# A change to a kernel

A Trainium2 kernel in raw Bass. Each change is traced through the code before it is run; then its result is given, and at the end why.

## The inputs

From the reference program:

~~~python
kernel_name = 'mk_adj_preln_d4_adj_r2_3ebd68'
~~~

The reference program's inputs, by name, type and shape:

~~~text
x: float32 [128, 64, 256]
adj: float32 [64, 64]
L0_gnn_Wq: float32 [256, 256]
L0_gnn_bq: float32 [256]
L0_gnn_Wk: float32 [256, 256]
L0_gnn_bk: float32 [256]
L0_gnn_Wv: float32 [256, 256]
L0_gnn_bv: float32 [256]
L0_gnn_Wo: float32 [256, 256]
L0_gnn_bo: float32 [256]
L1_gnn_w_qkv: float32 [256, 768]
L1_gnn_w_proj: float32 [256, 256]
L1_gnn_b_proj: float32 [256]
L1_gnn_ln_gamma: float32 [256]
L1_gnn_ln_beta: float32 [256]
L2_gnn_W: float32 [256, 256]
L2_gnn_a: float32 [512, 1]
L2_gnn_beta: float32 [1]
L3_gnn_w3_w: float32 [256, 512]
L3_gnn_w3_b: float32 [256]
L3_gnn_u3_w: float32 [256, 256]
L3_gnn_u3_b: float32 [256]
L3_gnn_w4_w: float32 [256, 512]
L3_gnn_w4_b: float32 [256]
L3_gnn_w5_w: float32 [256, 512]
L3_gnn_w5_b: float32 [256]
L3_gnn_u5_w: float32 [256, 256]
L3_gnn_u5_b: float32 [256]
~~~

## The kernel

This version passes the check below. Parts that the changes do not touch are left out, as marked.

~~~python
import concourse.bass as bass
from concourse import mybir
from contextlib import ExitStack
import numpy as np
F32 = mybir.dt.float32
F32R = mybir.dt.float32r
ALU = mybir.AluOpType
ACT = mybir.ActivationFunctionType
AX = mybir.AxisListType
B, N, D = 128, 64, 256
HEADS = 8
HD = D // HEADS
P = 128
EPS = 1e-5
ALPHA = 0.2
TILES = B * N // P
CT = 4
CW = CT * P
CHUNKS = TILES // CT
FT = D // P
BANK = 512
STEPS = 3
MASKED = -3e38
def wait(eng, sem, count):
    if not isinstance(count, int) or count > 0:
        eng.wait_ge(sem, count)
def wait_apart(eng, sem, count):
    if not isinstance(count, int):
        eng.wait_ge(sem, 1)
    eng.wait_ge(sem, count)
class Phase(ExitStack):
    def __init__(self, nc):
        super().__init__()
        self.handles = []
        self.callback(self.clear, nc)
    def semaphore(self, nc, name):
        self.handles.append(nc.alloc_semaphore(name))
        return self.handles[-1]
    def clear(self, nc):
        nc.clear_and_free_semaphores(self.handles)
        nc.all_engine_barrier()
def f32(ap):
    return ap.bitcast(F32)
class Parts:
    def __init__(self, ctx, nc, name, shape):
        self.hi = ctx.enter_context(nc.sbuf_tensor(name + "_hi", shape, F32R))
        self.lo = ctx.enter_context(nc.sbuf_tensor(name + "_lo", shape, F32R))
def product(pe, out, stationary, moving, begins=True, ends=True):
    terms = []
    for s, m in zip(stationary, moving):
        terms += [(s[0], m[0]), (s[0], m[1]), (s[1], m[0])]
    for n, (s, m) in enumerate(terms):
        last = pe.matmul(out, s, m, start=(begins and n == 0),
                         stop=(ends and n == len(terms) - 1))
    return last
def pair(parts, *index):
    return parts.hi[index], parts.lo[index]
def spread_rows(ap, times):
    return ap.rearrange("(a n) -> a n", a=1).to_broadcast([times, ap.shape[0]])
def load_columns(ap):
    return ap.rearrange("(f p) -> p f", p=P)
def attention_phase(nc, x, ident, psum, layers, first_load, later):
    scores, ring = psum
    R = P // HD
    T = 2 * CHUNKS
    SCALE = float(np.float32(1.0) / np.sqrt(np.float32(HD)))
    with Phase(nc) as ctx:
        def sb(name, shape, dt=F32):
            return ctx.enter_context(nc.sbuf_tensor(f"at_{name}", shape, dt))
        def sem(name):
            return ctx.semaphore(nc, f"at_{name}")
# ... lines 72 to 151 left out
        X_CUTS = [0, 1, 3, CHUNKS]
# ... lines 153 to 157 left out
        def exists(c):
            return not isinstance(c, int) or 0 <= c < T
        def layer_of(c, lay):
            return c // CHUNKS if isinstance(c, int) else lay
        def in_first(c, lay):
            return exists(c) and layer_of(c, lay) == 0
        def in_second(c, lay):
            return exists(c) and layer_of(c, lay) == 1
        def x_of(c, lay, t, width):
            return x[:, bass.ds((c - layer_of(c, lay) * CHUNKS) * CT + t, width), :]
# ... lines 168 to 180 left out
        with nc.Block() as block:
            @block.sync
            def _(sp):
# ... lines 184 to 195 left out
                for n, name in enumerate(names):
                    sp.dma_start(stage[:, n, :, :], w1["w" + name]).then_inc(w1_loaded, 16)
                later.load(sp)
            @block.gpsimd
            def _(pool):
# ... lines 201 to 203 left out
                def norms(i, par, lay):
                    of_x, of_o = exists(i + 2), in_second(i - 3, lay)
                    if not (of_x or of_o):
                        return
                    cols = slice(0 if of_x else CT, 2 * CT if of_o else CT)
                    k = i + 2
                    if of_x:
# ... lines 211 to 225 left out
                def shift(i, par, r):
                    pool.wait_ge(s_max, i * R + r + 1)
                    sr = s[:, par, r, :, :, :].rearrange("p t m k -> p (t m) k")
                    pool.tensor_tensor(sr, sr, mx[:, r, :].unsqueeze(2).to_broadcast([P, CT * 2, N]),
                                       ALU.subtract).then_inc(s_shifted, 1)
                def normalise(i, par, r):
                    pool.wait_ge(p_rtotal, i * R + r + 1)
                    sr = s[:, par, r, :, :, :].rearrange("p t m k -> p (t m) k")
                    pool.tensor_tensor(sr, sr, rtotal[:, r, :].unsqueeze(2).to_broadcast([P, CT * 2, N]),
                                       ALU.mult).then_inc(p_ready, 1)
# ... lines 236 to 277 left out
            def _(act):
                def normalise(i, par, lay):
                    act.wait_ge(rstd_ready, i + 3)
                    if exists(i + 1):
                        wait(act, xT_ready, (i + 2) * FT)
                    for t in range(CT):
                        last = act.activation(hn[:, t:t + 1, :], x_of(i + 2, lay, t, 1), ACT.Relu,
                                              bias=shift_by[:, par, t:t + 1], scale=rstd[:, par, t:t + 1])
                    last.then_inc(hn_ready, 1)
                def split_high(c):
                    for f in range(FT):
                        act.wait_ge(xT_ready, c * FT + f + 1)
                        act.activation(hT.hi[:, f, :], ring[:, f, :], ACT.Copy).then_inc(hT_hi_ready, 1)
                def copy_projection(c, n, dst, lay):
                    for m in range(FT):
                        act.wait_ge(qk_ready, c * 2 * FT + n * FT + m + 1)
                        bank = ring[:, (2 + m) if n == 0 else m, :]
                        if layer_of(c, lay) == 0:
                            ins = act.activation(dst[:, m, :], bank, ACT.Identity, bias=col_bias[:, n, m:m + 1])
                        else:
                            ins = act.activation(dst[:, m, :], bank, ACT.Copy)
                        ins.then_inc(qk_copied, 1)
                def exponential(i, par, r):
                    act.wait_ge(s_shifted, i * R + r + 1)
                    act.activation(s[:, par, r, :, :, :], s[:, par, r, :, :, :], ACT.Exp).then_inc(p_exp, 1)
                def copy_v(c, vpar):
                    for g in range(2):
                        act.wait_ge(v_ready, c * 2 + g + 1)
                        act.activation(v[:, vpar, 2 * g:2 * g + 2, :],
                                       ring[:, 2 + g, :].rearrange("p (t c) -> p t c", t=2),
                                       ACT.Copy).then_inc(v_copied, 1)
                def body(i, par, lay):
                    if exists(i - 1):
                        for r in range(R):
                            act.wait_ge(pT_ready, (i - 1) * R + r + 1)
                            act.activation(pT[:, r, :, :].rearrange("p t q -> p (t q)"), ring[:, r, :],
                                           ACT.Copy).then_inc(pT_copied, 1)
                    if exists(i + 1):
                        split_high(i + 1)
# ... lines 317 to 330 left out
                    if exists(i - 1):
                        for g in range(2):
                            act.wait_ge(oT_ready, (i - 1) * 2 + g + 1)
                            act.activation(
                                oT.hi[:].rearrange("p m (t g q) -> p g t m q", t=CT, g=2)[:, g],
                                ring[:, g, :].rearrange("p (t m q) -> p t m q", t=CT, m=FT),
                                ACT.Copy).then_inc(oT_hi_ready, 1)
                    if exists(i):
                        exponential(i, par, R - 1)
# ... lines 340 to 348 left out
                    if isinstance(i, int) and i == -1:
                        act.wait_ge(w_loaded[3], 16)
                        act.activation(parts[0]["o"].hi[:], stage[:, 3, :, :], ACT.Copy).then_inc(w_hi_ready, 1)
                        act.activation(bv_rows[:], col_bias[:, 2, :].unsqueeze(2).to_broadcast([P, FT, P]), ACT.Copy)\
                            .then_inc(bv_spread, 1)
                    if isinstance(i, int) and i == CHUNKS - 3:
                        act.wait_ge(w1_loaded, 16 * len(names))
                        for n in range(len(names)):
                            act.activation(parts[1][names[n]].hi[:], stage[:, n, :, :], ACT.Copy)\
                                .then_inc(w_hi_ready, 1)
                for n in range(3):
                    if n == 1:
                        normalise(-2, 0, 0)
                    act.wait_ge(w_loaded[n], 16)
                    act.activation(parts[0][names[n]].hi[:], stage[:, n, :, :], ACT.Copy).then_inc(w_hi_ready, 1)
                iterations(act, body, 3)
            @block.vector
            def _(dve):
                def carry(sm, count):
                    dve.wait_ge(sm, count)
                    dve.memset(carrier[:], 0.0)
# ... lines 370 to 382 left out
                def o_norm_stats(c, d, op):
                    for t in range(CT):
                        last = dve.bn_stats(stats[:, CT + t, :], o[:, op, t, :])
                    last.then_inc(o_bn, 1)
                    dve.wait_ge(rstd_ready, c + 5)
                    carry(o_bn, d + 1)
                    for t in range(CT):
                        last = dve.bn_aggr(mean_var[:, CT + t, :], stats[:, CT + t, :])
                    last.then_inc(o_stats_ready, 1)
                def split_low(l, which):
                    for n in which:
                        dve.wait_ge(w_hi_ready, l * len(names) + n + 1)
                        dve.tensor_tensor(parts[l][names[n]].lo[:], stage[:, n, :, :], f32(parts[l][names[n]].hi[:]),
                                          ALU.subtract).then_inc(w_lo_ready, 1)
                def sr(par, r):
                    return s[:, par, r, :, :, :].rearrange("p t m k -> p (t m) k")
                def mask_and_max(i, par, r, lay):
                    dve.wait_ge(s_ready, i + 1)
                    dve.scalar_tensor_tensor(
                        sr(par, r), scores[:, r, :].rearrange("p (a k) -> p a k", k=N), SCALE,
                        masks[layer_of(i, lay)][:].unsqueeze(1).to_broadcast([P, CT * 2, N]),
                        ALU.mult, ALU.add).then_inc(s_masked, 1)
                    dve.wait_ge(s_masked, i * R + r + 1)
                    dve.reduce_max(mx[:, r, :], sr(par, r), AX.X).then_inc(s_max, 1)
                def sums(i, par, r):
                    dve.wait_ge(p_exp, i * R + r + 1)
                    dve.reduce_sum(total[:, r, :], sr(par, r), AX.X).then_inc(p_total, 1)
                    dve.wait_ge(p_total, i * R + r + 1)
                    dve.reciprocal(rtotal[:, r, :], total[:, r, :]).then_inc(p_rtotal, 1)
                def take_out(c, g, op, lay):
                    dve.wait_ge(out_ready, c * 2 + g + 1)
                    ob = ring[:, 2 + g, :].rearrange("p (t c) -> p t c", t=2)
                    if layer_of(c, lay) == 0:
                        xc = x_of(c, lay, 2 * g, 2)
                        dve.tensor_tensor(xc, xc, ob, ALU.add).then_inc(x_done, 1)
                    else:
                        dve.tensor_tensor(o[:, op, 2 * g:2 * g + 2, :], ob,
                                          out_bias[1][:].unsqueeze(1).to_broadcast([P, 2, D]),
                                          ALU.add).then_inc(x_done, 1)
                def body(i, par, lay):
# ... lines 423 to 427 left out
                    if exists(i + 1):
                        for f in range(FT):
                            dve.wait_ge(hT_hi_ready, (i + 1) * FT + f + 1)
                            dve.tensor_tensor(hT.lo[:, f, :], ring[:, f, :], f32(hT.hi[:, f, :]),
                                              ALU.subtract).then_inc(hT_lo_ready, 1)
                    if exists(i):
# ... lines 434 to 446 left out
                    if exists(i - 1):
                        c = i - 1
                        for g in range(2):
                            dve.wait_ge(oT_hi_ready, c * 2 + g + 1)
                            dve.tensor_tensor(
                                oT.lo[:].rearrange("p m (t g q) -> p g t m q", t=CT, g=2)[:, g],
                                ring[:, g, :].rearrange("p (t m q) -> p t m q", t=CT, m=FT),
                                f32(oT.hi[:]).rearrange("p m (t g q) -> p g t m q", t=CT, g=2)[:, g],
                                ALU.subtract).then_inc(oT_lo_ready, 1)
                    if exists(i):
# ... lines 457 to 489 left out
            def _(pe):
                def columns(parts_, m):
                    return [pair(parts_, slice(None), k, slice(m * P, (m + 1) * P)) for k in range(FT)]
                hT_moving = [pair(hT, slice(None), k, slice(None)) for k in range(FT)]
                def scores_of(i):
                    for t in range(CT):
                        for g in range(2):
                            tok = slice(t * P + g * N, t * P + (g + 1) * N)
                            for m in range(2):
                                for r in range(R):
                                    rows = slice(r * HD, (r + 1) * HD)
                                    last = pe.matmul(
                                        scores[m * N:(m + 1) * N, r, (2 * t + g) * N:(2 * t + g + 1) * N],
                                        qT[rows, m, tok], kT[rows, m, tok], start=True, stop=True)
                    last.then_inc(s_ready, 1)
                def rows_product(stationary, weight, bank, g, signal, hT_split=None):
                    for t in (2 * g, 2 * g + 1):
                        if hT_split is not None and t % 2 == 1:
                            pe.wait_ge(hT_lo_ready, hT_split)
                        stat = [pair(stationary, slice(None), k, slice(t * P, (t + 1) * P)) for k in range(FT)]
                        mov = [pair(weight, slice(None), k, slice(None)) for k in range(FT)]
                        last = product(pe, ring[:, bank, (t % 2) * D:(t % 2 + 1) * D], stat, mov)
                    last.then_inc(signal, 1)
                def body(i, par, lay):
# ... lines 514 to 555 left out
                    if exists(i - 1):
# ... lines 557 to 560 left out
                        for t in range(CT):
                            for m in range(FT):
                                for r in range(R):
                                    for g in range(2):
                                        rows = slice(g * N, (g + 1) * N)
                                        last = pe.matmul(
                                            ring[r * HD:(r + 1) * HD, g, (t * FT + m) * N:(t * FT + m + 1) * N],
                                            v[rows, 1 - par, t, m * P + r * HD:m * P + (r + 1) * HD],
                                            pT[rows, r, t, m * N:(m + 1) * N], start=True, stop=True)
                                        if t == CT - 1 and m == FT - 1 and r == R - 1:
                                            last.then_inc(oT_ready, 1)
                    if exists(i + 1):
                        c = i + 1
                        own = parts[layer_of(c, lay)]
                        for n, name in enumerate(("q", "k")):
                            if isinstance(i, int) and i == -1:
# ... lines 577 to 581 left out
                            for m in range(FT):
# ... lines 583 to 586 left out
                                if n == 1 and exists(i - 1):
                                    pe.wait_ge(oT_lo_ready, (i - 1) * 2 + m + 1)
                                product(pe, ring[:, (2 + m) if n == 0 else m, :], columns(own[name], m), hT_moving)\
                                    .then_inc(qk_ready, 1)
                        if isinstance(i, int) and i == -1:
                            pe.wait_ge(w_lo_ready, 3)
                        for g in range(2):
                            pe.wait_ge(qk_copied, c * 2 * FT + g + 1)
                            rows_product(hT, own["v"], 2 + g, g, v_ready)
                    if isinstance(i, int) and i == 0:
                        pe.wait_ge(w_loaded[3], 16)
# ... lines 598 to 604 left out
class LaterWeights:
    def __init__(self, nc, ctx, a):
        def sb(name, shape):
            return ctx.enter_context(nc.sbuf_tensor(f"later_{name}", shape, F32))
# ... lines 609 to 614 left out
        self.w_loaded = ctx.enter_context(nc.semaphore("later_w_loaded"))
        self.b_loaded = ctx.enter_context(nc.semaphore("later_b_loaded"))
        self.ext_loaded = ctx.enter_context(nc.semaphore("later_ext_loaded"))
# ... lines 618 to 632 left out
def graph_and_recurrence_phase(nc, x, ident, psum, a, weights, out):
    high, ring = psum
    GROUPS = CHUNKS // 2
    HALVES = 2 * STEPS
    WX = D + 2
    with Phase(nc) as ctx:
        def sb(name, shape, dt=F32):
            return ctx.enter_context(nc.sbuf_tensor(f"gr_{name}", shape, dt))
        def sem(name):
            return ctx.semaphore(nc, f"gr_{name}")
        class Norm:
            def __init__(self, tag):
                self.stats = sb(f"{tag}_stats", [P, CT, 6])
                self.mean_var = sb(f"{tag}_mean_var", [P, CT, 2])
                self.var_eps = sb(f"{tag}_var_eps", [P, CT])
                self.minus_mean = sb(f"{tag}_minus_mean", [P, CT])
                self.rstd = sb(f"{tag}_rstd", [P, 2, CT])
                self.shift_by = sb(f"{tag}_shift_by", [P, 2, CT])
                self.bn_done = sem(f"{tag}_bn_done")
                self.stats_ready = sem(f"{tag}_stats_ready")
                self.steps = sem(f"{tag}_norm_steps")
                self.ready = sem(f"{tag}_norm_ready")
                self.hn_ready = sem(f"{tag}_hn_ready")
# ... lines 656 to 679 left out
        bias_half = sb("bias_half", [P, 2, FT])
        adjT = sb("adjT", [P, P])
        h0 = [sb(f"h0_{q}", [P, FT, CW]) for q in "ab"]
        hp = [Parts(ctx, nc, f"gr_hp_{q}", [P, FT, CW]) for q in "ab"]
        agg = Parts(ctx, nc, "gr_agg", [P, FT, CW])
        hu = sb("hu", [P, FT, CW])
        r = sb("r", [P, FT, CW])
# ... lines 687 to 730 left out
        tok_ready = sem("tok_ready")
        tok_copied = sem("tok_copied")
        hu_ready = sem("hu_ready")
        hu_copied = sem("hu_copied")
        agg_ready = sem("agg_ready")
        agg_hi_ready = sem("agg_hi_ready")
        agg_lo_ready = sem("agg_lo_ready")
        r_ready = sem("r_ready")
        r_added = sem("r_added")
        r_done = sem("r_done")
        z_ready = sem("z_ready")
        z_added = sem("z_added")
        z_done = sem("z_done")
        rh_done = sem("rh_done")
# ... lines 745 to 758 left out
        class Half:
            def __init__(self, g, k):
# ... lines 761 to 782 left out
                self.left_before = group * 2 - 1 if self.k == 1 and not (fixed and group == 0) else None
                self.later = group * (HALVES - 2) + self.k
                self.before_step = STEPS - 1 if self.k == 0 else (self.k - 1) // 2
                even, odd = group * 2 + 2, group * 2 + 3
# ... lines 787 to 794 left out
            def h_before(self):
                return h0[self.other] if self.before_step == 0 else h[self.other]
        def halves(eng, body):
            for k in range(HALVES + 1):
                body(Half(0, k))
            with eng.Fori(1, GROUPS - 2) as g:
                for k in range(1, HALVES + 1):
                    body(Half(g, k))
            for g in range(GROUPS - 2, GROUPS):
                for k in range(1, HALVES + 1):
                    body(Half(g, k))
        def x_of(c, t, width):
            return x[:, bass.ds(c * CT + t, width), :]
        def prep_bank(n):
            return high[:, n % 4, :]
        with nc.Block() as block:
            @block.sync
            def _(sp):
# ... lines 813 to 816 left out
                for g in range(2):
                    sp.dma_start(adjT[g * N:(g + 1) * N, g * N:(g + 1) * N], a["adj"].rearrange("i j -> j i"))\
                        .then_inc(adj_loaded, 16)
                dst = out.rearrange("b n d -> (b n) d").rearrange("(t p) d -> p t d", p=P)
# ... lines 821 to 825 left out
            def _(pool):
                pool.memset(minus_half[:], -0.5).then_inc(const_ready, 1)
                pool.memset(eps[:], EPS).then_inc(const_ready, 1)
                pool.memset(adjT[:], 0.0).then_inc(adj_cleared, 1)
                pool.memset(att[:], 0.0).then_inc(att_cleared, 1)
                pool.wait_ge(const_ready, 2)
                def norm(ln, c, q):
                    pool.wait_ge(ln.stats_ready, c + 1)
                    wait(pool, ln.hn_ready, c - 1)
                    pool.tensor_tensor(ln.var_eps[:], ln.mean_var[:, :, 1], eps[:], ALU.add).then_inc(ln.steps, 1)
                    pool.tensor_scalar(ln.minus_mean[:], ln.mean_var[:, :, 0], -1.0, 1.0, ALU.mult, ALU.mult)\
                        .then_inc(ln.steps, 1)
                    pool.wait_ge(ln.steps, c * 3 + 2)
                    pool.tensor_tensor(ln.rstd[:, q, :], ln.var_eps[:], minus_half[:], ALU.pow).then_inc(ln.steps, 1)
                    pool.wait_ge(ln.steps, c * 3 + 3)
                    pool.tensor_tensor(ln.shift_by[:, q, :], ln.minus_mean[:], ln.rstd[:, q, :], ALU.mult)\
                        .then_inc(ln.ready, 1)
                def shift(c):
                    pool.wait_ge(e_max, c + 1)
                    pool.tensor_tensor(e[:], e[:], mx[:].unsqueeze(2).to_broadcast([P, CT, N]),
                                       ALU.subtract).then_inc(e_shifted, 1)
                def group(g):
                    norm(gn, g * 2 + 2, 0)
                    norm(gn, g * 2 + 3, 1)
                    shift(g * 2 + 2)
                    norm(rn, g * 2 + 2, 0)
                    shift(g * 2 + 3)
                    norm(rn, g * 2 + 3, 1)
# ... lines 854 to 863 left out
            def _(act):
                def normalise(ln, dst, c, q, read=None):
                    if not isinstance(c, int):
                        act.wait_ge(ln.ready, 1)
                    act.wait_ge(ln.ready, c + 1)
                    if read is not None:
                        wait(act, *read)
                    for t in range(CT):
                        last = act.activation(dst[:, t:t + 1, :], x_of(c, t, 1), ACT.Relu,
                                              bias=ln.shift_by[:, q, t:t + 1], scale=ln.rstd[:, q, t:t + 1])
                    last.then_inc(ln.hn_ready, 1)
                def graph_normalise(c, q):
                    normalise(gn, g_hn, c, q, (g_xT_ready, c * FT))
                def graph_high(c):
                    for f in range(FT):
                        act.wait_ge(g_xT_ready, c * FT + f + 1)
                        act.activation(g_hT.hi[:, f, :], ring[:, f, :], ACT.Copy).then_inc(g_hT_hi_ready, 1)
                def copy_hw(c, t):
                    act.wait_ge(hw_ready, c * CT + t + 1)
                    act.activation(hw[:, t, :], ring[:, 2 + t % 2, 0:WX], ACT.Copy).then_inc(hw_copied, 1)
                def exponential(c):
                    act.wait_ge(e_shifted, c + 1)
                    act.activation(e[:], e[:], ACT.Exp).then_inc(e_exp, 1)
                def graph_out(c):
                    wait(act, g_x_done, c)
                    for g in range(2):
                        act.wait_ge(y_ready, c * 2 + g + 1)
                        act.activation(y_neg[:, 2 * g:2 * g + 2, :], ring[:, 2 + g, :].rearrange("p (t c) -> p t c", t=2),
                                       ACT.Relu, scale=-1.0).then_inc(y_read, 1)
                    act.wait_ge(y_read, c * 2 + 2)
                    act.activation(y_neg[:], y_neg[:], ACT.Exp, scale=-1.0).then_inc(y_exp_ready, 1)
                def enter(c, me):
                    for f in range(FT):
                        act.wait_ge(xT_ready, c * FT + f + 1)
                        act.activation(hp[me].hi[:, f, :], ring[:, 2 + f, :], ACT.Copy)
                        act.activation(h0[me][:, f, :], ring[:, 2 + f, :], ACT.Copy).then_inc(h0_hi_ready, 1)
                def body(s):
                    n = s.n
                    if s.step > 0:
                        for q in range(2):
                            act.wait_ge(tok_ready, (s.later - 2) * 2 + q + 1)
                            act.activation(tok[:, 2 * q:2 * q + 2, :],
                                           ring[:, q, :].rearrange("p (t d) -> p t d", t=2), ACT.Copy)\
                                .then_inc(tok_copied, 1)
                    if not s.first:
                        for m in range(FT):
                            act.wait_ge(z_added, (n - 1) * FT + m + 1)
                            act.activation(z[:, m, :], z[:, m, :], ACT.Tanh, bias=bias_half[:, 0, m:m + 1], scale=0.5)\
                                .then_inc(z_done, 1)
                    if not s.last:
                        act.wait_ge(hu_ready, n * FT + 1)
                        act.activation(hu[:, 0, :], ring[:, 2, :], ACT.Copy).then_inc(hu_copied, 1)
                    if not s.first:
                        act.wait_ge(rh_done, n)
                        act.activation(rhp.hi[:], r[:], ACT.Copy).then_inc(rh_hi_ready, 1)
                    if s.graph_b is not None:
                        exponential(s.graph_b)
                    if not s.last:
                        act.wait_ge(hu_ready, (n + 1) * FT)
                        act.activation(hu[:, 1, :], ring[:, 3, :], ACT.Copy).then_inc(hu_copied, 1)
                    if s.graph_a is not None:
                        graph_high(s.graph_a)
                    if not s.last:
                        for m in range(FT):
                            act.wait_ge(agg_ready, n * FT + m + 1)
                            act.activation(agg.hi[:, m, :], high[:, m, :], ACT.Copy).then_inc(agg_hi_ready, 1)
                    if not s.first:
                        for m in range(FT):
                            act.wait_ge(hv_ready, (n - 1) * FT + m + 1)
                            act.activation(hv[:, m, :], high[:, 2 + m, :], ACT.Tanh, bias=bias[:, 2, m:m + 1])\
                                .then_inc(hv_done, 1)
                    if s.graph_a is not None:
                        copy_hw(s.graph_a, 0)
                        copy_hw(s.graph_a, 1)
                    if s.enters is not None:
                        enter(s.enters, s.other)
                    if s.norm is not None and s.k == 4:
                        normalise(rn, hn[0], s.norm, 0, (agg_ready, (n - 3) * FT))
                    for m in range(FT):
                        if not s.first:
                            act.wait_ge(h_done, (n - 1) * FT + m + 1)
                            if s.before_step < STEPS - 1:
                                act.activation(hp[s.other].hi[:, m, :], h[s.other][:, m, :], ACT.Copy)\
                                    .then_inc(h_hi_ready, 1)
                    for m in range(FT):
                        if not s.last:
                            act.wait_ge(r_added, n * FT + m + 1)
                            act.activation(r[:, m, :], r[:, m, :], ACT.Tanh, bias=bias_half[:, 1, m:m + 1], scale=0.5)\
                                .then_inc(r_done, 1)
                    if s.graph_a is not None:
                        copy_hw(s.graph_a, 2)
                        copy_hw(s.graph_a, 3)
                    if s.graph_b is not None:
                        graph_out(s.graph_b)
                    if s.norm is not None and s.k == 5:
                        normalise(rn, hn[1], s.norm, 1, (agg_ready, (n - 3) * FT))
                    if s.graph_norm is not None:
                        graph_normalise(s.graph_norm, 0 if s.k == 0 else 1)
                graph_normalise(0, 0)
                act.wait_ge(wa_steps, 2)
                act.activation(g_w.hi[:], w_ext[:], ACT.Copy).then_inc(gw_hi_ready, 1)
                act.activation(wa2.hi[:], w_ext[:, :, D + 1:D + 2].to_broadcast([P, FT, P]), ACT.Copy)\
                    .then_inc(gw_hi_ready, 1)
                graph_high(0)
                graph_normalise(1, 1)
                for n, m in enumerate(mats):
                    act.wait_ge(wT_ready, n + 1)
                    act.activation(wT[m].hi[:], prep_bank(n).rearrange("p (k o) -> p k o", k=FT), ACT.Copy,
                                   scale=0.5 if m == "u5" else 1.0).then_inc(wT_hi_ready, 1)
                for t in range(CT):
                    copy_hw(0, t)
                graph_high(1)
                exponential(0)
# ... lines 977 to 987 left out
            def _(dve):
# ... lines 989 to 1002 left out
                def recurrence_stats(c):
                    x_stats(rn, c, g_x_done)
                def graph_low(c):
                    for f in range(FT):
                        dve.wait_ge(g_hT_hi_ready, c * FT + f + 1)
                        dve.tensor_tensor(g_hT.lo[:, f, :], ring[:, f, :], f32(g_hT.hi[:, f, :]),
                                          ALU.subtract).then_inc(g_hT_lo_ready, 1)
                def graph_scores(c):
                    dve.wait_ge(s2_ready, c + 1)
                    dve.wait_ge(hw_copied, (c + 1) * CT)
                    for g in range(2):
                        rows = slice(g * N, (g + 1) * N)
                        s2 = ring[rows, 2, :].rearrange("p (t g j) -> p t g j", g=2, j=N)[:, :, g, :]
                        last = dve.tensor_tensor(e[rows, :, :], s2,
                                                 hw[rows, :, D:D + 1].to_broadcast([N, CT, N]), ALU.add)
                    last.then_inc(e_sum, 1)
                    dve.wait_ge(e_sum, c + 1)
# ... lines 1020 to 1025 left out
                def graph_attention(c):
                    dve.wait_ge(e_exp, c + 1)
                    dve.reduce_sum(total[:], e[:], AX.X).then_inc(e_total, 1)
                    dve.wait_ge(e_total, c + 1)
                    dve.reciprocal(rtotal[:], total[:]).then_inc(e_rtotal, 1)
                    dve.wait_ge(e_rtotal, c + 1)
                    wait(dve, attT_ready, c)
                    for g in range(2):
                        rows = slice(g * N, (g + 1) * N)
                        last = dve.tensor_tensor(att[rows, :, g, :], e[rows, :, :],
                                                 rtotal[rows, :].unsqueeze(2).to_broadcast([N, CT, N]), ALU.mult)
                    last.then_inc(att_ready, 1)
                def copy_attT(c):
                    wait(dve, y_ready, c * 2)
                    dve.wait_ge(attT_ready, c + 1)
                    dve.tensor_tensor(attT[:], ring[:, 2, :].rearrange("p (t q) -> p t q", q=P),
                                      beta_ident[:].unsqueeze(1).to_broadcast([P, CT, P]), ALU.add)\
                        .then_inc(attT_copied, 1)
                def graph_out(c):
                    for g in range(2):
                        dve.wait_ge(y_read, c * 2 + g + 1)
                        xc = x_of(c, 2 * g, 2)
                        dve.scalar_tensor_tensor(xc, ring[:, 2 + g, :].rearrange("p (t c) -> p t c", t=2), 0.0, xc,
                                                 ALU.max, ALU.add).then_inc(x_plus_pos, 1)
                    dve.wait_ge(x_plus_pos, c * 2 + 2)
                    dve.wait_ge(y_exp_ready, c + 1)
                    xc = x_of(c, 0, CT)
                    dve.tensor_tensor(xc, xc, y_neg[:], ALU.add).then_inc(g_x_done, 1)
                def enter(c, me):
                    for f in range(FT):
                        dve.wait_ge(h0_hi_ready, c * FT + f + 1)
                        dve.tensor_tensor(hp[me].lo[:, f, :], ring[:, 2 + f, :], f32(hp[me].hi[:, f, :]),
                                          ALU.subtract).then_inc(h0_lo_ready, 1)
                def leave(c):
                    for q in range(2):
                        dve.wait_ge(final_ready, c * 2 + q + 1)
                        xc = x_of(c, 2 * q, 2)
                        dve.tensor_tensor(xc, xc, ring[:, 2 + q, :].rearrange("p (t d) -> p t d", t=2),
                                          ALU.add).then_inc(x_done, 1)
                def update(s, m):
                    n = s.n
                    old, new = s.h_before(), h[s.other]
                    dve.wait_ge(hv_done, (n - 1) * FT + m + 1)
                    dve.tensor_tensor(hv[:, m, :], hv[:, m, :], old[:, m, :], ALU.subtract).then_inc(hv_minus_h, 1)
                    dve.wait_ge(hv_minus_h, (n - 1) * FT + m + 1)
                    dve.scalar_tensor_tensor(hv[:, m, :], z[:, m, :], 1.0, hv[:, m, :], ALU.add, ALU.mult)\
                        .then_inc(hv_gated, 1)
                    dve.wait_ge(hv_gated, (n - 1) * FT + m + 1)
                    dve.scalar_tensor_tensor(new[:, m, :], hv[:, m, :], 0.5, old[:, m, :], ALU.mult, ALU.add)\
                        .then_inc(h_done, 1)
                def body(s):
                    n = s.n
                    if not s.first:
                        dve.wait_ge(r_done, n * FT)
                        dve.scalar_tensor_tensor(r[:], r[:], 1.0, s.h_before()[:], ALU.add, ALU.mult).then_inc(rh_done, 1)
                        dve.wait_ge(rh_hi_ready, n)
                        dve.tensor_tensor(rhp.lo[:], r[:], f32(rhp.hi[:]), ALU.subtract).then_inc(rh_lo_ready, 1)
                    if s.graph_b is not None:
                        graph_attention(s.graph_b)
                    if s.graph_a is not None:
                        graph_low(s.graph_a)
                    if not s.last:
                        for m in range(FT):
                            dve.wait_ge(agg_hi_ready, n * FT + m + 1)
                            dve.tensor_tensor(agg.lo[:, m, :], high[:, m, :], f32(agg.hi[:, m, :]),
                                              ALU.subtract).then_inc(agg_lo_ready, 1)
                    if s.stats is not None:
                        recurrence_stats(s.stats)
                    if s.graph_stats is not None:
                        x_stats(gn, s.graph_stats)
                    if not s.first:
                        dve.wait_ge(z_done, n * FT)
                        update(s, 0)
                    if s.graph_b is not None:
                        copy_attT(s.graph_b)
                    if not s.first:
                        update(s, 1)
                    if not s.last:
                        dve.wait_ge(hu_copied, (n + 1) * FT)
                        for m in range(FT):
                            dve.wait_ge(r_ready, n * FT + m + 1)
                            dve.tensor_tensor(r[:, m, :], ring[:, m, :], hu[:, m, :], ALU.add).then_inc(r_added, 1)
                    if s.enters is not None:
                        enter(s.enters, s.other)
                    if not s.first and s.before_step < STEPS - 1:
                        for m in range(FT):
                            dve.wait_ge(h_hi_ready, (s.later - 1) * FT + m + 1)
                            dve.tensor_tensor(hp[s.other].lo[:, m, :], h[s.other][:, m, :],
                                              f32(hp[s.other].hi[:, m, :]), ALU.subtract).then_inc(h_lo_ready, 1)
                    if not s.last:
                        for m in range(FT):
                            dve.wait_ge(z_ready, n * FT + m + 1)
                            dve.tensor_tensor(z[:, m, :], high[:, m, :], hu[:, m, :], ALU.add).then_inc(z_added, 1)
                    if s.graph_a is not None:
                        graph_scores(s.graph_a)
                    if s.graph_b is not None:
                        graph_out(s.graph_b)
                    if s.leaves is not None:
                        leave(s.leaves)
                x_stats(gn, 0)
                dve.wait_ge(weights.ext_loaded, 16 * 6)
                for n in range(2):
                    last = dve.tensor_tensor(wa_terms[:, :, 0:D] if n == 0 else wa_terms[:, :, D:2 * D], w_ext[:, :, 0:D],
                                             a_rows[:, n, :].unsqueeze(1).to_broadcast([P, FT, D]), ALU.mult)
                last.then_inc(wa_steps, 1)
                dve.wait_ge(wa_steps, 1)
                for n in range(2):
                    last = dve.reduce_sum(w_ext[:, :, D + n], wa_terms[:, :, n * D:(n + 1) * D], AX.X)
                last.then_inc(wa_steps, 1)
                x_stats(gn, 1)
                dve.wait_ge(weights.w_loaded, 16 * 3)
                dve.tensor_tensor(w_stage[:, :, :, 0:D], w_stage[:, :, :, 0:D], w_stage[:, :, :, D:2 * D], ALU.add)\
                    .then_inc(halves_added, 1)
                dve.wait_ge(gw_hi_ready, 1)
                dve.tensor_tensor(g_w.lo[:], w_ext[:], f32(g_w.hi[:]), ALU.subtract).then_inc(gw_lo_ready, 1)
                dve.wait_ge(gw_hi_ready, 2)
                dve.tensor_tensor(wa2.lo[:], w_ext[:, :, D + 1:D + 2].to_broadcast([P, FT, P]), f32(wa2.hi[:]),
                                  ALU.subtract).then_inc(gw_lo_ready, 1)
                graph_low(0)
# ... lines 1145 to 1151 left out
                for n, m in enumerate(mats):
                    dve.wait_ge(wT_hi_ready, n + 1)
                    bank = prep_bank(n).rearrange("p (k o) -> p k o", k=FT)
                    dve.scalar_tensor_tensor(wT[m].lo[:], bank, 0.5 if m == "u5" else 1.0, f32(wT[m].hi[:]),
                                             ALU.mult, ALU.subtract).then_inc(wT_lo_ready, 1)
                dve.wait_ge(att_cleared, 1)
# ... lines 1158 to 1172 left out
            def _(pe):
                def columns(parts_, m):
                    return [pair(parts_, slice(None), k, slice(m * P, (m + 1) * P)) for k in range(FT)]
                def moving(parts_):
                    return [pair(parts_, slice(None), k, slice(None)) for k in range(FT)]
                def transposes(rows, bank, signal):
                    for f in range(FT):
                        for t in range(CT):
                            last = pe.transpose(ring[:, bank + f, t * P:(t + 1) * P], rows[:, t, f * P:(f + 1) * P],
                                                ident[:])
                        last.then_inc(signal, 1)
                def graph_rows(c):
                    pe.wait_ge(gn.hn_ready, c + 1)
                    transposes(g_hn, 0, g_xT_ready)
                def graph_product(c, t):
                    stat = [pair(g_hT, slice(None), k, slice(t * P, (t + 1) * P)) for k in range(FT)]
                    product(pe, ring[:, 2 + t % 2, 0:WX], stat, moving(g_w)).then_inc(hw_ready, 1)
                def graph_s2(c):
                    pe.wait_ge(hw_copied, c * CT + 3)
                    product(pe, ring[:, 2, :], moving(wa2), moving(g_hT)).then_inc(s2_ready, 1)
                def graph_attT(c):
                    pe.wait_ge(att_ready, c + 1)
                    for t in range(CT):
                        last = pe.transpose(ring[:, 2, t * P:(t + 1) * P],
                                            att[:, t, :, :].rearrange("p g j -> p (g j)"), ident[:])
                    last.then_inc(attT_ready, 1)
                def graph_aggregate(c):
                    pe.wait_ge(attT_copied, c + 1)
                    for g in range(2):
                        for t in (2 * g, 2 * g + 1):
                            last = pe.matmul(ring[:, 2 + g, (t % 2) * D:(t % 2 + 1) * D], attT[:, t, :],
                                             hw[:, t, 0:D], start=True, stop=True)
                        last.then_inc(y_ready, 1)
                def enter(c, q):
                    pe.wait_ge(rn.hn_ready, c + 1)
                    transposes(hn[q], 2, xT_ready)
                def body(s):
                    n = s.n
                    if not s.last:
                        if s.step > 0:
                            pe.wait_ge(h_done, (n - 1) * FT)
                            pe.wait_ge(r_added, n * FT)
                            for q in range(2):
                                for t in (2 * q, 2 * q + 1):
                                    for f in range(FT):
                                        at = (t % 2) * D + f * P
                                        last = pe.transpose(ring[:, q, at:at + P],
                                                            h[s.me][:, f, t * P:(t + 1) * P], ident[:])
                                last.then_inc(tok_ready, 1)
                        if s.step == 0:
                            pe.wait_ge(h0_lo_ready, (s.chunk + 1) * FT)
                        else:
                            pe.wait_ge(h_lo_ready, (s.later - 1) * FT)
                        if s.left is not None:
                            pe.wait_ge(x_done, (s.left + 1) * 2)
                        if s.left_before is not None:
                            pe.wait_ge(x_done, (s.left_before + 1) * 2)
                        if s.left is None and not s.first:
                            pe.wait_ge(hu_copied, n * FT)
                        if s.after_a is not None:
                            pe.wait_ge(e_sum, s.after_a + 1)
                        if s.after_b is not None:
                            pe.wait_ge(x_plus_pos, (s.after_b + 1) * 2)
                        for m in range(FT):
                            product(pe, ring[:, 2 + m, :], columns(wT["u3"], m), moving(hp[s.me])).then_inc(hu_ready, 1)
                        if s.step > 0:
                            pe.wait_ge(tok_copied, (s.later - 1) * 2)
                        if s.graph_a is not None:
                            if s.step == 0:
                                pe.wait_ge(r_added, n * FT)
                            graph_rows(s.graph_a)
                        if not s.first:
                            pe.wait_ge(z_added, n * FT)
                        rows = hn[s.me] if s.step == 0 else tok
                        for m in range(FT):
                            for t in range(CT):
                                last = pe.matmul(high[:, m, t * P:(t + 1) * P], rows[:, t, m * P:(m + 1) * P],
                                                 adjT[:], start=True, stop=True)
                            last.then_inc(agg_ready, 1)
                    if not s.first:
                        pe.wait_ge(rh_lo_ready, n)
                        for m in range(FT):
                            product(pe, high[:, 2 + m, :], columns(wT["u5"], m), moving(rhp), begins=False)\
                                .then_inc(hv_ready, 1)
                    if s.enters is not None or s.graph_a is not None or s.graph_b is not None:
                        pe.wait_ge(hu_copied, (n + 1) * FT)
                    if s.enters is not None:
                        enter(s.enters, s.other)
                    if s.graph_a is not None:
                        pe.wait_ge(g_hT_lo_ready, (s.graph_a + 1) * FT)
                        graph_product(s.graph_a, 0)
                        graph_product(s.graph_a, 1)
                    if s.graph_b is not None:
                        graph_attT(s.graph_b)
                    if not s.last:
                        pe.wait_ge(agg_lo_ready, (n + 1) * FT)
                        if s.step == 0 and not s.first and s.graph_a is None:
                            pe.wait_ge(r_added, n * FT)
                        for m in range(FT):
                            product(pe, ring[:, m, :], columns(wT["w4"], m), moving(agg)).then_inc(r_ready, 1)
                    if s.graph_a is not None:
                        for t in (2, 3):
                            pe.wait_ge(hw_copied, s.graph_a * CT + t - 1)
                            graph_product(s.graph_a, t)
                    if s.graph_b is not None:
                        graph_aggregate(s.graph_b)
                    if not s.last:
                        for m in range(FT):
                            product(pe, high[:, m, :], columns(wT["w3"], m), moving(agg)).then_inc(z_ready, 1)
                    if s.graph_a is not None:
                        graph_s2(s.graph_a)
                    if s.leaves is not None:
                        pe.wait_ge(h_done, n * FT)
                        if s.enters is not None:
                            pe.wait_ge(h0_lo_ready, (s.enters + 1) * FT)
                        elif not s.last:
                            pe.wait_ge(hu_copied, (n + 1) * FT)
                        else:
                            pe.wait_ge(x_done, s.leaves * 2)
                        for q in range(2):
                            for t in (2 * q, 2 * q + 1):
                                for f in range(FT):
                                    at = (t % 2) * D + f * P
                                    last = pe.transpose(ring[:, 2 + q, at:at + P],
                                                        h[s.other][:, f, t * P:(t + 1) * P], ident[:])
                            last.then_inc(final_ready, 1)
                    if not s.last:
                        if not s.first:
                            pe.wait_ge(hv_done, n * FT)
                        for m in range(FT):
                            product(pe, high[:, 2 + m, :], columns(wT["w5"], m), moving(agg), ends=False)
                graph_rows(0)
                pe.wait_ge(halves_added, 1)
# ... lines 1306 to 1341 left out
def build(nc, a, out):
    with ExitStack() as ctx:
        x = ctx.enter_context(nc.sbuf_tensor("x", [P, TILES, D], F32))
        ident = ctx.enter_context(nc.sbuf_tensor("ident", [P, P], F32))
        scores = ctx.enter_context(nc.psum_tensor("scores", [P, 4, BANK], F32))
        ring = ctx.enter_context(nc.psum_tensor("ring", [P, 4, BANK], F32))
        ident_steps = ctx.enter_context(nc.semaphore("ident_steps"))
        ctx.enter_context(nc.allow_non_contiguous_dma(reason="small transposed and replicated loads"))
        with nc.Block() as block:
            @block.gpsimd
            def _(pool):
                pool.memset(ident[:], 0.0).then_inc(ident_steps, 1)
                pool.wait_ge(ident_steps, 1)
                pool.affine_select(out=ident[:], in_=ident[:], compare_op=ALU.not_equal, fill=1.0, base=0,
                                   pattern=[[-1, P]], channel_multiplier=1).then_inc(ident_steps, 1)
                pool.wait_ge(ident_steps, 2)
        def rows(ap):
            return ap.rearrange("(k p) n -> p k n", p=P)
        adj = a["adj"]
        wqkv = rows(a["L1_gnn_w_qkv"])
        first = dict(adj=adj, wq=rows(a["L0_gnn_Wq"]), wk=rows(a["L0_gnn_Wk"]), wv=rows(a["L0_gnn_Wv"]),
                     wo=rows(a["L0_gnn_Wo"]), bq=a["L0_gnn_bq"], bk=a["L0_gnn_bk"], bv=a["L0_gnn_bv"],
                     bo=a["L0_gnn_bo"])
        second = dict(wq=wqkv[:, :, 0:D], wk=wqkv[:, :, D:2 * D], wv=wqkv[:, :, 2 * D:3 * D],
                      wo=rows(a["L1_gnn_w_proj"]), bo=a["L1_gnn_b_proj"], gamma=a["L1_gnn_ln_gamma"],
                      beta=a["L1_gnn_ln_beta"])
        weights = LaterWeights(nc, ctx, a)
        attention_phase(nc, x, ident, (scores, ring), (first, second), a["x"], weights)
        graph_and_recurrence_phase(nc, x, ident, (scores, ring), a, weights, out)
INPUTS = ["x", "adj", "L0_gnn_Wq", "L0_gnn_bq", "L0_gnn_Wk", "L0_gnn_bk", "L0_gnn_Wv", "L0_gnn_bv",
# ... lines 1372 to 1375 left out
def kernel(**inputs):
# ... lines 1377 to 1382 left out
    for name in INPUTS:
        v = np.ascontiguousarray(inputs[name])
        arrays[f"in_{name}"] = v
        handles[name] = nc.dram_tensor(f"in_{name}", v.shape, mb.dt.from_np(v.dtype), kind="ExternalInput").ap()
    out = nc.dram_tensor("out_x", (B, N, D), mb.dt.float32, kind="ExternalOutput").ap()
# ... lines 1388 to 1391 left out
~~~

## The check

Each version is built for the chip and then run in the instruction-level simulator with its race detector on. The run must end, and the outputs must be finite and agree with the reference within bounds. A version can fail by a data race, a semaphore race, a deadlock, NaN or inf, wrong values, a read of memory that it has not written, or a refusal by the build. The simulator fills memory that was never written with NaN and refuses most reads of bytes that still belong to an earlier tile.

## Change 1, to the kernel above

~~~diff
--- before.py
+++ after.py
@@ -924,9 +924,11 @@
                     if s.graph_a is not None:
                         graph_high(s.graph_a)
                     if not s.last:
-                        for m in range(FT):
-                            act.wait_ge(agg_ready, n * FT + m + 1)
-                            act.activation(agg.hi[:, m, :], high[:, m, :], ACT.Copy).then_inc(agg_hi_ready, 1)
+                        for g in range(2):
+                            act.wait_ge(agg_ready, n * FT + g + 1)
+                            act.activation(agg.hi[:].rearrange("p m (t g q) -> p g m t q", t=CT, g=2)[:, g],
+                                           high[:, g, :].rearrange("p (m t q) -> p m t q", m=FT, t=CT), ACT.Copy)\
+                                .then_inc(agg_hi_ready, 1)
                     if not s.first:
                         for m in range(FT):
                             act.wait_ge(hv_ready, (n - 1) * FT + m + 1)
@@ -1085,9 +1087,11 @@
                     if s.graph_a is not None:
                         graph_low(s.graph_a)
                     if not s.last:
-                        for m in range(FT):
-                            dve.wait_ge(agg_hi_ready, n * FT + m + 1)
-                            dve.tensor_tensor(agg.lo[:, m, :], high[:, m, :], f32(agg.hi[:, m, :]),
+                        for g in range(2):
+                            dve.wait_ge(agg_hi_ready, n * FT + g + 1)
+                            dve.tensor_tensor(agg.lo[:].rearrange("p m (t g q) -> p g m t q", t=CT, g=2)[:, g],
+                                              high[:, g, :].rearrange("p (m t q) -> p m t q", m=FT, t=CT),
+                                              f32(agg.hi[:]).rearrange("p m (t g q) -> p g m t q", t=CT, g=2)[:, g],
                                               ALU.subtract).then_inc(agg_lo_ready, 1)
                     if s.stats is not None:
                         recurrence_stats(s.stats)
@@ -1236,19 +1240,25 @@
                         for m in range(FT):
                             product(pe, ring[:, 2 + m, :], columns(wT["u3"], m), moving(hp[s.me])).then_inc(hu_ready, 1)
                         if s.step > 0:
-                            pe.wait_ge(tok_copied, (s.later - 1) * 2)
+                            wait_apart(pe, tok_copied, (s.later - 1) * 2)
                         if s.graph_a is not None:
                             if s.step == 0:
                                 pe.wait_ge(r_added, n * FT)
                             graph_rows(s.graph_a)
                         if not s.first:
-                            pe.wait_ge(z_added, n * FT)
+                            wait_apart(pe, z_added, n * FT)
                         rows = hn[s.me] if s.step == 0 else tok
-                        for m in range(FT):
-                            for t in range(CT):
-                                last = pe.matmul(high[:, m, t * P:(t + 1) * P], rows[:, t, m * P:(m + 1) * P],
-                                                 adjT[:], start=True, stop=True)
-                            last.then_inc(agg_ready, 1)
+                        for t in range(CT):
+                            for m in range(FT):
+                                for g in range(2):
+                                    own = slice(g * N, (g + 1) * N)
+                                    for c in range(2):
+                                        f = m * P + c * N
+                                        last = pe.matmul(
+                                            high[c * N:(c + 1) * N, g, (m * CT + t) * N:(m * CT + t + 1) * N],
+                                            rows[own, t, f:f + N], adjT[own, own], start=True, stop=True)
+                                    if t == CT - 1 and m == FT - 1:
+                                        last.then_inc(agg_ready, 1)
                     if not s.first:
                         pe.wait_ge(rh_lo_ready, n)
                         for m in range(FT):
~~~

### Trace

1. The diff, in order.
   - ACT, `agg.hi` copy: the loop index becomes `g`. It reads `high[:, g, :]` as (m t q), writes the `g` half of every 128-token tile of `agg.hi` for both m, waits on `agg_ready` and increments `agg_hi_ready`.
   - DVE, `agg.lo` subtraction: the same views, with `agg_hi_ready` in and `agg_lo_ready` out.
   - PE: two `wait_ge` calls become `wait_apart`, on `tok_copied` and `z_added`.
   - PE, aggregation: 8 matmuls of 128x128x128 become 32 of 64x64x64 into banks 0 and 1 of `high`. `agg_ready` is incremented at t=3, m=1, once per g.

2. Arithmetic of the new matmul. The old one gave `high[f, m, t*128+q'] = sum_k rows[k, t, m*128+f] * adjT[k, q']`. `adjT` is cleared by `pool.memset(adjT[:], 0.0)` and loaded only at `adjT[g * N:(g + 1) * N, g * N:(g + 1) * N]`. For q' in group g, only k in group g contributes. The new operands are `rows[own, t, f:f + N]` (K=64, M=64) and `adjT[own, own]` (K=64, N=64). With f = m*128 + c*64, the output partitions c*64.. carry features c*64.. of block m. The dropped products are the zero blocks, so the values are equal.

3. Does the output cover the bank, so that no unwritten word is read? The column start is `(m * CT + t) * N`. For m=0, t=0 it is 0, for m=0, t=3 it is 192, for m=1, t=0 it is 256, and for m=1, t=3 it is 448, ending at 512. With c=0 and c=1 the partitions are 0-63 and 64-127. Each of banks 0 and 1 is fully written: 8 blocks of 64 columns by 2 halves. This closes for NaN and for bounds.

4. Do the consumers unpack in that order? `high[:, g, :].rearrange("p (m t q) -> p m t q", m=FT, t=CT)` has strides 256, 64, 1. The destination `"p m (t g q) -> p g m t q"` with `[:, g]` has shape p, 2, 4, 64 and strides 512, 128, 1 from offset g*64. Element (m=1, t=2, q=5, g=1) comes from bank 1, column 256+128+5=389, and lands at m=1, token 256+64+5=325, which is tile 2, group 1, node 5. That matches what `moving(agg)` expects in slices of t*128+g*64+q. DVE uses the identical view for `f32(agg.hi[:])`, so hi and lo agree.

5. Are the operands legal? Each has a partition dimension and three free dimensions with step 1 innermost; m and t even merge, since 512 = 4*128. DVE has one PSUM input, `high`, and one SBUF input. Writes go to SBUF. The printed `oT` copies use the same number of free dimensions with a less regular order. For the matmul, stationary and moving both start at partition g*64, and the output starts at c*64. Row and column positions are therefore 0 or 64, each agreeing with its operands, as the Trainium skill's TensorE page requires. The output is fp32 and 64 columns lie in one bank.

6. Can two row tiles meet in one PSUM bank? The Trainium skill's PSUM page warns that TensorE writes from different row tiles of one tiling mode into one bank and quadrant at the same time raise a collision. Row tile 0 has g=0 and writes only `high[:, 0]`; row tile 64 has g=1 and writes only `high[:, 1]`. The two column tiles c=0 and c=1 of one g share the bank but use different quadrants and the same row tile. Choosing `g` as the bank index closes this. The neighbours before are full-row products or transposes into `ring`; those after are full-row u5 products into banks 2 and 3, or work on `ring`.

7. Do the `start=True` flags damage an open group? They clear bits for bank g and the written quadrants. The open group, w5 with `ends=False` and u5 with `begins=False`, lives in `high[:, 2 + m]`, banks 2 and 3. Within banks 0 and 1 each matmul is a complete group in its own columns, and clearing bits leaves data. The later w3 product begins with its own start over the whole bank.

8. Semaphore counts. `if t == CT - 1 and m == FT - 1` sits after the c loop, inside g, so there are two increments per step: after (3,1,g=0,c=1) and after (3,1,g=1,c=1). For n=0 ACT waits 1 then 2; for n=1, 3 then 4; for a loop step n=20, 41 then 42. At the odd value all g=0 matmuls have been issued earlier, and the TensorE page states that matmuls complete in program order even across tiles, so bank 0 is complete. PE may still be writing bank 1 while ACT reads bank 0, which is a different bank. At the even value everything is finished, which keeps `(agg_ready, (n - 3) * FT)` valid for the rewrite of `hn`.

9. Could ACT overwrite `agg.hi` while PE still reads the previous step's value? The last reader for n-1 is the w5 product, ahead of step n's aggregation on PE. The first `agg_ready` increment of step n follows it, and completion is in order. `agg.lo` is written after `agg_hi_ready`, so it inherits this. Splitting by g instead of m means each write touches both m blocks, but no reader starts on half: PE waits `agg_lo_ready, (n + 1) * FT` before w4, w3 and w5.

10. Bank conflicts between ACT and DVE: DVE reads bank g after `agg_hi_ready` reaches n*2+g+1, that is after ACT's read of that bank. ACT's g=1 write and DVE's g=0 read of `agg.hi` are disjoint 64-element runs. The z product overwrites banks 0 and 1 only after both lows. Step n's aggregation overwrites old z only after `z_added` = 2n, all of step n-1.

11. Can `wait_apart` hang or skip? With an int it always issues the wait. `tok_copied` is used only where step > 0: at k=2 of group 0, later is 2, giving the value 2. `z_added` at n=1 gives 2. Both were already waited on unconditionally. With a register count an additional wait for 1 comes first; both semaphores count up and passed 1 in group 0, and the real wait follows. Neither a hang nor a lost ordering results.

12. Names: `own`, `c` and `f` are local in PE `body` and not read later there; `last` and `rows` are bound before use. The waits for the `adjT` load are in lines left out, and the bytes read are a subset of those read before. `tok` and `hn` reads keep their guards, `tok_copied` and the wait on `h0_lo_ready`.

13. Weighing: no fault was met. The riskiest access is the pair of 64-row tiles writing PSUM close together while ACT starts on the first bank. It is closed by `high[c * N:(c + 1) * N, g, ...]`, one bank per row tile, and by the increment on each g's final matmul. The forecast is a pass, with residual doubt over the builder's handling of tiled matmuls and register waits.

Verdict before the run: it passes the check (chance of passing: 90 in 100).

### Result

The version passed the check. It also gave the right result on a Trainium2 chip.

## Why change 1 passed

A near version failed with a data race:

~~~text
PsumBankConflict: PSUM bank conflict (core 0): PE WRITE(scores) and the earlier PE WRITE(scores) both use PSUM bank 0, partitions 0-31, and nothing orders them: the earlier instruction is PE instruction #7305 and engine PE is only synchronized with PE instructions through #7290. PSUM collision: two Tensor Engine matmuls from different row tiles (stationary operands at SBUF partitions 64 and 0, tiling mode 64x64) write the same PSUM bank quadrant (partitions 0-63 and 0-63) without ordering. The PE array runs different row tiles of one tiling mode concurrently; on trn2 this is NRT error 1004 (PSUM_COLLISION) at 4 or more fp32 columns per matmul and silently wrong sums at 1-2 columns.
[cut]
~~~

From that version to this one (the hunks that bear on the fault; 2 others are left out):

~~~diff
--- before.py
+++ after.py
@@ -1246,14 +1250,13 @@
                         rows = hn[s.me] if s.step == 0 else tok
                         for t in range(CT):
-                            for turn in range(2):
+                            for m in range(FT):
                                 for g in range(2):
-                                    m = 1 - turn if g == 0 else turn
                                     own = slice(g * N, (g + 1) * N)
                                     for c in range(2):
                                         f = m * P + c * N
                                         last = pe.matmul(
-                                            high[c * N:(c + 1) * N, m, t * P + g * N:t * P + (g + 1) * N],
+                                            high[c * N:(c + 1) * N, g, (m * CT + t) * N:(m * CT + t + 1) * N],
                                             rows[own, t, f:f + N], adjT[own, own], start=True, stop=True)
-                                    if t == CT - 1 and turn == 1:
+                                    if t == CT - 1 and m == FT - 1:
                                         last.then_inc(agg_ready, 1)
                     if not s.first:
~~~

The change turns each aggregation matmul into 64-row tiles. `own` starts at partition 0 for g=0 and at 64 for g=1, so two row tiles of the PE array are in use. The easiest break was both of them writing one PSUM bank. The line that prevents it is `high[c * N:(c + 1) * N, g, (m * CT + t) * N:(m * CT + t + 1) * N]`: row tile 0 writes bank 0 only and row tile 64 writes bank 1 only. The two `c` tiles that share a bank have the same row tile and different quadrants.

The near version indexed the bank by `m`, with `m = 1 - turn if g == 0 else turn`. In turn 0, g=1 writes bank 0 from partition 64. In turn 1, g=0 writes bank 0 from partition 0, with no wait between. The message reports bank 0, stationary operands at partitions 64 and 0, tiling mode 64x64. It gives an id only for the earlier instruction, so this is likely the pair.

The rule comes from the message and from the Trainium skill's PSUM page: different row tiles may not access one bank's quadrant at the same time, and software must order them. Alternating banks by turn did not do that.

The trace in hindsight. The forecast was right. Step 6 decided it: it asks whether two row tiles meet in one bank and closes the question with `g` as bank index, the very property the near version lacks. Recounted: 32 matmuls, column starts 0, 192, 256 and 448, column 389 to token 325, and waits 41 and 42 at n=20 all hold. Step 12 leaves the wait for the `adjT` load to left-out lines. Step 13's doubt about the builder and tiled matmuls is settled by the passing build, and the right result on the chip adds support for the tiling there. The register waits of step 11 also built and ran.

To carry over. When full-row matmuls are split into row tiles, list each tile's stationary start partition beside its PSUM bank and quadrant in issue order. Check that no two different row tiles of one tiling mode write the same bank quadrant without an ordering wait or an explicit drain; alternating banks between turns is not such an ordering.
